# A change to a kernel

A Trainium2 kernel in Tile for eight cores. Each change is traced through the code before it is run; then its result is given, and at the end why.

## The inputs

From the reference program:

~~~python
kernel_name = 'mk_vit_tower_d1_tok_img1024_r4_361add'
~~~

The reference program's inputs, by name, type and shape, before any split over the cores:

~~~text
x: bfloat16 [16, 1, 1024, 256]
L0_tok_W1: bfloat16 [256, 128]
L0_tok_b1: bfloat16 [128]
L0_tok_W2: bfloat16 [128, 1]
L0_tok_b2: bfloat16 [1]
L0_attn_W_k: bfloat16 [256, 256]
L0_attn_W_v: bfloat16 [256, 256]
L0_attn_W_q: bfloat16 [256, 256]
L0_ffn_W1: bfloat16 [8, 1024, 256]
L0_ffn_b1: bfloat16 [8, 1024]
L0_ffn_W2: bfloat16 [8, 256, 1024]
L0_ffn_b2: bfloat16 [8, 256]
~~~

## The kernel

This version passes the check below.

~~~python
import concourse.bass as bass
import concourse.tile as tile
from concourse import mybir
from concourse.libnrt import PhysicalAddress, get_dma_mask_from_physical, logical_to_physical_core_id
from concourse.masks import make_identity
F32 = mybir.dt.float32
BF = mybir.dt.bfloat16
AF = mybir.ActivationFunctionType
OP = mybir.AluOpType
ET = mybir.EngineType
T = 16
D = 256
NH = 16
HW = 1024
def input_shard_spec():
    c = ("core_a", "core_b", "hbm")
    return {
        "x": (None, None, c, None),
        "L0_ffn_W1": (c, None, None),
        "L0_ffn_b1": (c, None),
        "L0_ffn_W2": (c, None, None),
        "L0_ffn_b2": (c, None),
    }
def kernel(tc, ins, outs):
    nc = tc.nc
    x = ins["x"]
    out = outs[0]
    PE, ACT, DVE, POOL = nc.tensor, nc.scalar, nc.vector, nc.gpsimd
    BATCHES = [(0, 3), (3, 6), (6, 9), (9, 11), (11, 12), (12, 13), (13, 14), (14, 15), (15, 16)]
    GROUPS = [(0, 2), (2, 4), (4, 6), (6, 8), (8, 10), (10, 12), (12, 14), (14, 15), (15, 16)]
    from contextlib import ExitStack
    with ExitStack() as es:
        es.enter_context(nc.allow_low_precision(reason="bf16 state and activations"))
        cp = es.enter_context(tc.sbuf_pool(name="const", bufs=1))
        sp = es.enter_context(tc.sbuf_pool(name="state", bufs=2))
        wp = es.enter_context(tc.sbuf_pool(name="work", bufs=2))
        xs = cp.tile([128, T, D], BF, name="xs")
        xv = x[:, 0, :, :].rearrange("t b d -> b t d")
        wn = cp.tile([128, 3, 2, D], BF, name="wn")
        w1 = cp.tile([128, 8, D], BF, name="w1")
        w2 = cp.tile([128, 2, 1024], BF, name="w2")
        b1 = cp.tile([128, 8], BF, name="b1")
        b2 = cp.tile([1, D], BF, name="b2")
        def ldx(eng, i):
            eng.dma_start(out=xs[:, 4 * i:4 * i + 4, :], in_=xv[:, 4 * i:4 * i + 4, :])
        def ldw(eng, i):
            nm = ("L0_attn_W_k", "L0_attn_W_q", "L0_attn_W_v")[i]
            eng.dma_start(out=wn[:, i], in_=ins[nm][:, :].rearrange("(c p) d -> p c d", p=128))
        ident = cp.tile([128, 128], BF, name="ident")
        nident = cp.tile([128, 128], BF, name="nident")
        eps = cp.tile([128, 1], F32, name="eps")
        sel = cp.tile([128, 128], BF, name="sel")
        mhalf = cp.tile([128, 4], F32, name="mhalf")
        scr = cp.tile([128, 1], F32, name="scr")
        wT = cp.tile([128, 2, 3 * D], BF, name="wT")
        xnT = cp.tile([128, 2, T * 128], BF, name="xnT")
        cdiag = cp.tile([128, 128], BF, name="cdiag")
        coff = cp.tile([128, 128], BF, name="coff")
        dg = cp.tile([128, T, 128], BF, name="dg")
        sd = cp.tile([128, T], F32, name="sd")
        wr = cp.tile([128, 2, 3 * D], BF, name="wr")
        qs = cp.tile([128, T, D], BF, name="qs")
        kn = cp.tile([128, T, D], BF, name="kn")
        mg = cp.tile([128, 3 * D], BF, name="mg")
        mall = cp.tile([128, 8, 3 * D], BF, name="mall")
        ybuf = cp.tile([128, T, D], BF, name="ybuf")
        xT = ybuf[:].rearrange("p t d -> p (t d)").rearrange("p (k b) -> p k b", k=2)
        recv = cp.tile([128, 7, T, D], BF, name="recv")
        hbuf = cp.tile([128, T, D], BF, name="hbuf")
        st = cp.tile([128, T, 6], F32, name="st")
        mv = cp.tile([128, T, 2], F32, name="mv")
        rs = cp.tile([128, T], F32, name="rs")
        ks = cp.tile([128, T, 32], F32, name="ks")
        st2 = cp.tile([128, T, 6], F32, name="st2")
        mv2 = cp.tile([128, T, 2], F32, name="mv2")
        ve2 = cp.tile([128, T], F32, name="ve2")
        rs2 = cp.tile([128, T], F32, name="rs2")
        nb2 = cp.tile([128, T], F32, name="nb2")
        w2T = cp.tile([128, 8, D], BF, name="w2T")
        kb = cp.tile([128, T, D], BF, name="kb")
        kr = cp.tile([128, T, 32], BF, name="kr")
        clo = cp.tile([1, D], BF, name="clo")
        groups = [list(range(8))]
        es.enter_context(tc.manual_schedule(engines={ET.PE, ET.Activation, ET.DVE, ET.Pool}))
        for i in range(2):
            nc.sync.dma_start(out=xs[:, 2 * i:2 * i + 2, :], in_=xv[:, 2 * i:2 * i + 2, :])
        ldw(nc.scalar, 0)
        ldx(nc.scalar, 1)
        ldx(nc.sync, 2)
        ldw(nc.sync, 2)
        ldx(nc.sync, 3)
        ldw(nc.sync, 1)
        nc.sync.dma_start(out=w2[:], in_=ins["L0_ffn_W2"][0].rearrange("(c p) o -> p c o", p=128))
        nc.sync.dma_start(out=w1[:], in_=ins["L0_ffn_W1"][0].rearrange("(c p) d -> p c d", p=128))
        nc.sync.dma_start(out=b1[:], in_=ins["L0_ffn_b1"][0].rearrange("(c p) -> p c", p=128))
        nc.sync.dma_start(out=b2[:], in_=ins["L0_ffn_b2"][:, :])
        DVE.memset(eps[:], 1e-5)
        ACT.activation(scr[:], eps[:], AF.Sqrt)
        make_identity(nc, ident[:])
        DVE.tensor_scalar(nident[:], ident[:], -1.0, None, OP.mult)
        POOL.memset(coff[:], -1.0 / D)
        DVE.tensor_tensor(cdiag[:], ident[:], coff[:], OP.add)
        POOL.memset(sel[:], 0.0)
        POOL.memset(sel[0:2, :], 1.0)
        POOL.memset(mhalf[:], -0.5)
        POOL.memset(mg[:, 2 * D:], 0.0)
        def recipk(b):
            kf = ks[:, 4 * b:4 * b + 4, :].rearrange("p t n -> p (t n)")
            DVE.scalar_tensor_tensor(ks[:, 4 * b:4 * b + 4, :], sd[:, 4 * b:4 * b + 4].unsqueeze(2).broadcast_to([128, 4, 32]), 1e-6, ks[:, 4 * b:4 * b + 4, :], OP.mult, OP.add)
            DVE.reciprocal(kr[:, 4 * b:4 * b + 4, :].rearrange("p t n -> p (t n)"), kf)
        def knmul(b):
            DVE.tensor_tensor(
                kn[:, 4 * b:4 * b + 4, :].rearrange("p t (c j n) -> p (t c) j n", c=2, j=8),
                kb[:, 4 * b:4 * b + 4, :].rearrange("p t (c j n) -> p (t c) j n", c=2, j=8),
                kr[:, 4 * b:4 * b + 4, :].rearrange("p t (c n) -> p (t c) n", c=2).unsqueeze(2).broadcast_to([128, 8, 8, NH]),
                OP.mult)
        def diag(t, eng):
            if eng is POOL:
                POOL.tensor_tensor(dg[:, t, :], ident[:], rs[:, t:t + 1].broadcast_to([128, 128]), OP.mult)
            else:
                DVE.tensor_scalar(dg[:, t, :], ident[:], rs[:, t:t + 1], None, OP.mult)
        def strans(u, pt):
            for i in range(2):
                t = 2 * u + i
                for kc in range(2):
                    PE.matmul(pt[:, i, kc, :], xs[:, t, kc * 128:(kc + 1) * 128], dg[:, t, :], start=(i == 0 and kc == 0), stop=True, skip_group_check=True)
        def scopy(u, pt, eng):
            o_ = xnT[:, :, 2 * u * 128:(2 * u + 2) * 128].rearrange("p k (i b) -> p i k b", i=2)
            (ACT.copy if eng is ACT else DVE.tensor_copy)(o_, pt)
        with tc.psum_pool(name="ps0", bufs=2) as p0:
            POOLSQ = (0, 1, 3, 4)
            ACTSQ = (2, 5, 7)
            pks = {}
            sqs = {}
            wps = {}
            def wtr(m):
                wps[m] = p0.tile([128, 2, 2, 128], BF, name="pt", bufs=3)
                for kc in range(2):
                    for c in range(2):
                        PE.transpose(wps[m][:, kc, c, :], wn[:, m, c, kc * 128:(kc + 1) * 128], ident[:])
            def wcp(m, kc, eng):
                o_ = wr[:, kc, m * D:(m + 1) * D].rearrange("p (c j n) -> p c j n", c=2, j=8)
                i_ = wps[m][:, kc].rearrange("p c (n j) -> p c j n", j=8)
                (ACT.copy if eng is ACT else DVE.tensor_copy)(o_, i_)
            def wcen(m):
                p = p0.tile([128, 2, D], F32, name="pk", bufs=4)
                for kc in range(2):
                    for k2 in range(2):
                        PE.matmul(p[:, kc, :], (cdiag if k2 == kc else coff)[:], wr[:, k2, m * D:(m + 1) * D], start=k2 == 0, stop=k2 == 1)
                wps[m] = p
            def wfin(m):
                ACT.copy(wT[:, :, m * D:(m + 1) * D], wps[m][:])
            def m_trans0(u):
                p = p0.tile([128, 2, 2, 128], BF, name="pt", bufs=3)
                for c in range(2):
                    for hc in range(2):
                        PE.transpose(p[:, c, hc, :], w2[:, hc, (2 * u + c) * 128:(2 * u + c + 1) * 128], ident[:])
                wps[10 + u] = p
            def m_tcopy0(u):
                ACT.copy(w2T[:, 2 * u:2 * u + 2, :].rearrange("p c (h o) -> p c h o", h=2), wps[10 + u][:])
            def stats(u):
                for t in (2 * u, 2 * u + 1):
                    DVE.bn_stats(st[:, t, :], xs[:, t, :])
            def aggr(u):
                for t in (2 * u, 2 * u + 1):
                    DVE.bn_aggr(mv[:, t, :], st[:, t, :])
            def stdv(b):
                ACT.activation(sd[:, 4 * b:4 * b + 4], mv[:, 4 * b:4 * b + 4, 1], AF.Sqrt, bias=eps[:, 0:1])
            pts0 = {}
            def xtr(u):
                pts0[u] = p0.tile([128, 2, 2, 128], BF, name="pt", bufs=3)
                for i in range(2):
                    for kc in range(2):
                        PE.transpose(pts0[u][:, i, kc, :], xs[:, 2 * u + i, kc * 128:(kc + 1) * 128], ident[:])
            def xcp(u, eng):
                o_ = xT[:, :, 2 * u * 128:(2 * u + 2) * 128].rearrange("p k (i b) -> p i k b", i=2)
                (ACT.copy if eng is ACT else DVE.tensor_copy)(o_, pts0[u][:])
            def kproj(u):
                pk = p0.tile([128, 2, D], F32, name="pk", bufs=4)
                for i in range(2):
                    t = 2 * u + i
                    for kc in range(2):
                        PE.matmul(pk[:, i, :], xT[:, kc, t * 128:(t + 1) * 128], wT[:, kc, 0:D], start=kc == 0, stop=kc == 1)
                pks[u] = pk
            def kcopy(u):
                ACT.copy(kb[:, 2 * u:2 * u + 2, :], pks[u][:])
                sqs[u] = hbuf[:, 2 * u:2 * u + 2, :]
                kv = kb[:, 2 * u:2 * u + 2, :]
                if u in ACTSQ:
                    ACT.activation(sqs[u], pks[u][:], AF.Square)
                else:
                    if u in POOLSQ:
                        POOL.tensor_tensor(sqs[u], kv, kv, OP.mult)
            def dsq(u):
                kv = kb[:, 2 * u:2 * u + 2, :]
                DVE.tensor_tensor(sqs[u], kv, kv, OP.mult)
            kps = {}
            def kred(b):
                kp = p0.tile([128, 128], F32, name="kp", bufs=1)
                for i in range(2):
                    sv = sqs[2 * b + i].rearrange("p t (c j n) -> p j t c n", c=2, j=8)
                    for j in range(8):
                        PE.matmul(kp[:, i * 64:(i + 1) * 64].rearrange("p (t c n) -> p t c n", t=2, c=2), ident[:], sv[:, j], start=j == 0 and i == 0, stop=j == 7, skip_group_check=True)
                kps[b] = kp
            def ksqrt(b):
                ACT.activation(ks[:, 4 * b:4 * b + 4, :].rearrange("p t n -> p (t n)"), kps[b][:], AF.Sqrt)
            warm = p0.tile([128, 512], F32, name="kp", bufs=1)
            def fill(n):
                for i in range(n):
                    PE.matmul(warm[:, 0:128], ident[:], nident[:], start=True, stop=True, skip_group_check=True)
            fill(14)
            xtr(0)
            stats(0)
            xcp(0, DVE)
            wtr(0)
            wcp(0, 0, ACT)
            wcp(0, 1, DVE)
            xtr(1)
            fill(2)
            xcp(1, DVE)
            wcen(0)
            wfin(0)
            aggr(0)
            xtr(2)
            xcp(2, DVE)
            kproj(0)
            kcopy(0)
            stats(1)
            for u in range(1, 8):
                if u + 2 < 8:
                    xtr(u + 2)
                    xcp(u + 2, DVE)
                if u == 2:
                    aggr(1)
                if u == 3:
                    stdv(0)
                kproj(u)
                kcopy(u)
                if u <= 4:
                    stats(u + 1)
                if u == 5:
                    aggr(2)
                    aggr(3)
                    DVE.reciprocal(rs[:, 0:4], sd[:, 0:4])
                    diag(0, DVE)
                    diag(1, DVE)
                if u == 6:
                    stdv(1)
            wtr(2)
            wcp(2, 0, DVE)
            wcp(2, 1, DVE)
            kred(0)
            ksqrt(0)
            px = p0.tile([128, 2, D], F32, name="pk", bufs=4)[:].rearrange("p i (k b) -> p i k b", k=2)
            strans(0, px)
            kred(1)
            ksqrt(1)
            wcen(2)
            wfin(2)
            dsq(6)
            stats(6)
            recipk(0)
            stats(7)
            DVE.reciprocal(rs[:, 4:8], sd[:, 4:8])
            for u in (4, 5, 6, 7):
                aggr(u)
            scopy(0, px, DVE)
            wtr(1)
            kred(2)
            ksqrt(2)
            kred(3)
            ksqrt(3)
            stdv(2)
            stdv(3)
            knmul(0)
            m_trans0(0)
            m_trans0(1)
            for t in range(2, 8):
                diag(t, POOL)
            ACT.activation(scr[:], eps[:], AF.Silu)
            wcp(1, 0, ACT)
            wcp(1, 1, ACT)
            wcen(1)
            wfin(1)
            m_tcopy0(0)
            m_tcopy0(1)
            DVE.reciprocal(rs[:, 8:16], sd[:, 8:16])
            for t in range(8, 16):
                diag(t, POOL)
        p1 = es.enter_context(tc.psum_pool(name="p1", bufs=1))
        S = [None, None]
        Q = {}
        dps = {}
        def bj(ap):
            return ap.rearrange("p (j n) -> p j n", j=8).unsqueeze(2).broadcast_to([128, 8, 8, NH])
        def v4(ap):
            return ap.rearrange("p (j i n) -> p j i n", j=8, i=8)
        def vproj(t):
            for h in range(2):
                d = p1.tile([128, 128], F32, name=f"dps{h}")
                for kc in range(2):
                    PE.matmul(d[:], xnT[:, kc, t * 128:(t + 1) * 128], wT[:, kc, 2 * D + h * 128:2 * D + (h + 1) * 128], start=kc == 0, stop=(kc == 1 and t == 0), skip_group_check=True)
                dps[t, h] = d
        qp = {}
        def qproj(u):
            p = p1.tile([128, 2, D], F32, name="qp")
            for i in range(2):
                t = 2 * u + i
                for kc in range(2):
                    PE.matmul(p[:, i, :], xnT[:, kc, t * 128:(t + 1) * 128], wT[:, kc, D:2 * D], start=kc == 0, stop=kc == 1)
            qp[u] = p
        def qcopy(u):
            ACT.copy(qs[:, 2 * u:2 * u + 2, :], qp[u][:])
        sqp = {}
        sls = {}
        def qred(t, h):
            if h == 0:
                sqp[t] = p1.tile([128, D], F32, name="sqp")
            for j in range(8):
                PE.matmul(sqp[t][:, h * 128:(h + 1) * 128], ident[:], Q[t, h][:, j * 128:(j + 1) * 128], start=(h == 0 and j == 0), stop=j == 7, skip_group_check=True)
        def silu(t):
            sl = wp.tile([128, D], BF, name="sl")
            sc = wp.tile([128, D], BF, name="sc")
            src = sqp[t][:].rearrange("p (c i n) -> p c i n", c=2, i=8)
            ACT.activation(sl[:].rearrange("p (c n i) -> p c i n", c=2, i=8), src, AF.Silu)
            ACT.copy(sc[:].rearrange("p (c n i) -> p c i n", c=2, i=8), src)
            sls[t] = (sl, sc)
        os_ = {}
        def post_o(t):
            os_[t] = wp.tile([128, D], BF, name="o")
            DVE.tensor_tensor(os_[t][:], sls[t][0][:], sls[t][1][:], OP.mult)
        def post_h(t):
            DVE.tensor_tensor(hbuf[:, t, :], os_[t][:], xs[:, t, :], OP.add)
        def post_s(t):
            DVE.bn_stats(st2[:, t, :], hbuf[:, t, :])
        def post_a(t):
            DVE.bn_aggr(mv2[:, t, :], st2[:, t, :])
        def group_of(t):
            for (a, b) in GROUPS:
                if a <= t < b:
                    return a, b
        def post_v(t):
            a, b = group_of(t)
            if t == b - 1:
                DVE.tensor_scalar(ve2[:, a:b], mv2[:, a:b, 1], 1e-5, None, OP.add)
                power(a, b)
        def post_n(t):
            a, b = group_of(t)
            if t == a:
                DVE.scalar_tensor_tensor(nb2[:, a:b], mv2[:, a:b, 0], -1.0, rs2[:, a:b], OP.mult, OP.mult)
        def power(a, b):
            POOL.tensor_tensor(rs2[:, a:b], ve2[:, a:b], mhalf[:, 0:b - a], OP.pow)
        hns = {}
        pts = {}
        hTs = {}
        zs = {}
        def hnorm(t, eng):
            hn = wp.tile([128, D], BF, name="hn")
            if eng is DVE:
                DVE.tensor_scalar(hn[:], hbuf[:, t, :], mv2[:, t, 0:1], rs2[:, t:t + 1], OP.subtract, OP.mult)
            else:
                ACT.activation(hn[:], hbuf[:, t, :], AF.Identity, bias=nb2[:, t:t + 1], scale=rs2[:, t:t + 1])
            hns[t] = hn
        def htrans(t):
            pt = p1.tile([128, 512], F32, name="pt")[:].bitcast(BF).rearrange("p (a k b) -> p a k b", a=4, k=2)
            for kc in range(2):
                PE.transpose(pt[:, 0, kc, :], hns[t][:, kc * 128:(kc + 1) * 128], ident[:])
            pts[t] = pt
        def hcopy(t):
            hT = wp.tile([128, 2, 128], BF, name="hT")
            ACT.copy(hT[:], pts[t][:, 0])
            hTs[t] = hT
        def zmm(t):
            g = t // 2
            z = p1.tile([128, 512], F32, name="z")[:, 0:D]
            PE.matmul(z, ident[:], hbuf[:, t, :], start=True, stop=False)
            PE.matmul(z, sel[:], mall[:, g, 2 * D:], start=False, stop=False)
            for kc in range(2):
                PE.matmul(z, hTs[t][:, kc, :], mall[:, g, kc * D:(kc + 1) * D], start=False, stop=kc == 1)
            zs[t] = z
        def ycopy(t):
            ACT.copy(ybuf[:, t, :], zs[t])
        P = {}
        U = {}
        dd = {}
        A = {}
        def mulP(t, h):
            P[h] = wp.tile([128, HW], BF, name=f"P{h}", bufs=1)
            for c in range(2):
                r = slice(c * 512, (c + 1) * 512)
                k = kn[:, t, h * 128 + c * 64:h * 128 + (c + 1) * 64].rearrange("p (j n) -> p j n", j=4).unsqueeze(2).broadcast_to([128, 4, 8, NH])
                DVE.tensor_tensor(P[h][:, r].rearrange("p (j i n) -> p j i n", j=4, i=8), S[h][:, r].rearrange("p (j i n) -> p j i n", j=4, i=8), k, OP.mult)
        def red(t, h):
            for j in range(8):
                PE.matmul(dps[t, h][:], nident[:], P[h][:, j * 128:(j + 1) * 128], start=False, stop=j == 7, skip_group_check=True)
        def delta(t, h):
            dd[h] = wp.tile([128, 128], BF, name=f"d{h}")
            ACT.copy(dd[h][:], dps[t, h][:])
        def mulU(t, h):
            U[h] = wp.tile([128, HW], BF, name=f"U{h}")
            DVE.tensor_tensor(
                v4(U[h][:]), dd[h][:].rearrange("p (i n) -> p i n", i=8).unsqueeze(1).broadcast_to([128, 8, 8, NH]),
                bj(kn[:, t, h * 128:(h + 1) * 128]), OP.mult)
        def addS():
            for c in range(2):
                A[0, c] = p1.tile([128, 512], F32, name=f"A{c}")
                PE.matmul(A[0, c][:], ident[:], S[0][:, c * 512:(c + 1) * 512], start=True, stop=False)
        def addU():
            for c in range(2):
                PE.matmul(A[0, c][:], ident[:], U[0][:, c * 512:(c + 1) * 512], start=False, stop=True)
        def addV():
            A[1] = wp.tile([128, HW], BF, name="A1")
            DVE.tensor_tensor(A[1][:], S[1][:], U[1][:], OP.add)
        def tanh(t, h):
            Sn = sp.tile([128, HW], BF, name=f"S{h}", bufs=3)
            if t == 0:
                ACT.activation(Sn[:], U[h][:], AF.Tanh)
            elif h == 0:
                for c in range(2):
                    ACT.activation(Sn[:, c * 512:(c + 1) * 512], A[0, c][:], AF.Tanh)
            else:
                for c in range(2):
                    ACT.activation(Sn[:, c * 512:(c + 1) * 512], A[1][:, c * 512:(c + 1) * 512], AF.Tanh)
            S[h] = Ss[t, h] = Sn
        Ss = {}
        def mulQ(t, h, eng):
            Q[t, h] = wp.tile([128, HW], BF, name=f"Q{h}", bufs=3)
            eng.tensor_tensor(v4(Q[t, h][:]), v4(Ss[t, h][:]), bj(qs[:, t, h * 128:(h + 1) * 128]), OP.mult)
        mp = {}
        def m_trans(u):
            p = p1.tile([128, 512], BF, name="z")[:].rearrange("p (c h i) -> p c h i", c=2, h=2)
            for c in range(2):
                for hc in range(2):
                    PE.transpose(p[:, c, hc, :], w2[:, hc, (2 * u + c) * 128:(2 * u + c + 1) * 128], ident[:])
            mp[u] = p
        def m_tcopy(u):
            ACT.copy(w2T[:, 2 * u:2 * u + 2, :].rearrange("p c (h o) -> p c h o", h=2), mp[u])
        def m_mm(hc, half):
            if half == 0:
                mp["m"] = p1.tile([128, 512], F32, name="z")
            for c in range(4 * half, 4 * half + 4):
                PE.matmul(mp["m"][:, 0:D], w1[:, c, hc * 128:(hc + 1) * 128], w2T[:, c, :], start=c == 0, stop=c == 7)
        def m_copy(hc):
            ACT.copy(mg[:, hc * D:(hc + 1) * D], mp["m"][:, 0:D])
        def m_bias():
            mp["b"] = p1.tile([128, 512], F32, name="z")
            for c in range(8):
                PE.matmul(mp["b"][0:1, 0:D], b1[:, c:c + 1], w2T[:, c, :], start=c == 0, stop=False)
            PE.matmul(mp["b"][0:1, 0:D], ident[0:1, 0:1], b2[:], start=False, stop=True)
        def m_bhi():
            ACT.copy(mg[0:1, 2 * D:], mp["b"][0:1, 0:D])
        def m_blo():
            PE.matmul(mp["b"][0:1, 0:D], nident[0:1, 0:1], mg[0:1, 2 * D:], start=False, stop=True, skip_group_check=True)
        def m_blc():
            ACT.copy(clo[:], mp["b"][0:1, 0:D])
            nc.sync.dma_start(out=mg[1:2, 2 * D:], in_=clo[:])
        with tc.collective(replica_groups=groups, shared_outs=[mall[:], recv[:]], sems=1 + len(BATCHES)) as cc:
            def m_send():
                cc.remote_dma_broadcast_einops(mall[:], mg[:], remote_sem=cc.sems[0], repeat="R p f -> S p R f")
                cc.wait_inc(cc.sems[0], 16, acquire=[mall[:]])
            def send(bi):
                t0, t1 = BATCHES[bi]
                sem = cc.sems[1 + bi]
                for arm in tc.SwitchCoreId([ET.Pool, ET.SP], n=256):
                    rank = arm.logical % 8
                    node = arm.node_id_4
                    base = arm.logical - rank
                    phys = [logical_to_physical_core_id(base + r, node) for r in range(8)]
                    if rank != 0:
                        dst = PhysicalAddress.from_phys(phys[0])
                        cc.remote_dma(
                            recv[:, rank - 1, t0:t1, :], ybuf[:, t0:t1, :], remote_sem=sem,
                            pid=dst.pnc, routing_id=dst.rid,
                            dma_engine_mask=get_dma_mask_from_physical(phys[rank], phys[0]))
                    else:
                        inc = sum(bin(get_dma_mask_from_physical(phys[r], phys[0])).count("1") for r in range(1, 8))
                        cc.wait_inc(sem, inc, acquire=[recv[:, :, t0:t1, :]])
                        ov = out[t0:t1].rearrange("t b d -> b t d")
                        nc.sync.dma_start(out=ov[0:128], in_=ybuf[:, t0:t1, :])
                        for t in range(t0, t1):
                            nc.sync.dma_start(out=out[t, 128:].rearrange("(r p) d -> p r d", p=128), in_=recv[:, :, t, :])
            done = [0]
            QDVE = (9,)
            def do_y(u):
                ycopy(u)
                if u == BATCHES[done[0]][1] - 1:
                    send(done[0])
                    done[0] += 1
            def m_all(f, *a):
                return lambda: f(*a)
            pxs = {}
            def early_pe(t):
                pxs[t + 1] = p1.tile([128, 512], F32, name="pt")[:].rearrange("p (i k b) -> p i k b", i=2, k=2)
                strans(t + 1, pxs[t + 1])
                if t > 0:
                    qproj(t)
            EARLY_ACT = {
                0: [m_all(m_tcopy, 2)],
                1: [m_all(m_tcopy, 3)],
                2: [m_all(m_copy, 0)],
                3: [m_all(m_copy, 1)],
                4: [m_all(m_bhi), m_all(m_blo), m_all(m_blc)],
            }
            EARLY_PE = {
                0: [m_all(m_trans, 2)],
                1: [m_all(m_trans, 3)],
                2: [m_all(m_mm, 0, 0), m_all(m_mm, 0, 1)],
                3: [m_all(m_mm, 1, 0), m_all(m_mm, 1, 1)],
                4: [m_all(m_bias)],
            }
            vproj(0)
            qproj(0)
            for t in range(T):
                last = t == T - 1
                hn_t, hc_t, y_t = t - 5, t - 6, t - 6
                if t > 0:
                    mulP(t, 0)
                    red(t, 0)
                if t >= 3:
                    post_a(t - 3)
                if hn_t >= 0:
                    post_n(hn_t)
                if hc_t >= 0:
                    htrans(hc_t)
                if t > 0:
                    mulP(t, 1)
                    red(t, 1)
                    addS()
                if t >= 3:
                    post_v(t - 3)
                if t >= 2:
                    silu(t - 2)
                delta(t, 0)
                if hc_t >= 0:
                    hcopy(hc_t)
                if hn_t >= 0:
                    hnorm(hn_t, ACT)
                delta(t, 1)
                if t == 0:
                    qcopy(0)
                if y_t >= 1:
                    do_y(y_t - 1)
                if t >= 2:
                    post_o(t - 2)
                mulU(t, 0)
                if t >= 2:
                    post_h(t - 2)
                mulU(t, 1)
                if t <= 6:
                    early_pe(t)
                if t == 7:
                    qproj(7)
                if t > 0:
                    addU()
                for f in EARLY_PE.get(t, ()):
                    f()
                if t > 0:
                    addV()
                if t - 1 in QDVE:
                    mulQ(t - 1, 1, DVE)
                if t >= 2:
                    post_s(t - 2)
                if t in (0, 2, 4):
                    recipk(t // 2 + 1)
                if t in (1, 3, 5):
                    knmul(t // 2 + 1)
                tanh(t, 0)
                tanh(t, 1)
                if t <= 6:
                    scopy(t + 1, pxs[t + 1], ACT)
                if 1 <= t <= 7:
                    qcopy(t)
                for f in EARLY_ACT.get(t, ()):
                    f()
                mulQ(t, 0, DVE if last else POOL)
                if t not in QDVE:
                    mulQ(t, 1, DVE if last else POOL)
                if hc_t >= 0:
                    zmm(hc_t)
                if t + 1 < T:
                    vproj(t + 1)
                if t == 5:
                    m_send()
                if t >= 1:
                    qred(t - 1, 0)
                    qred(t - 1, 1)
            htrans(10)
            post_a(13)
            post_v(13)
            hnorm(11, DVE)
            silu(14)
            do_y(9)
            hcopy(10)
            zmm(10)
            htrans(11)
            post_o(14)
            post_h(14)
            qred(15, 0)
            qred(15, 1)
            post_s(14)
            do_y(10)
            hcopy(11)
            zmm(11)
            post_a(14)
            silu(15)
            post_v(14)
            hnorm(12, DVE)
            htrans(12)
            post_o(15)
            post_h(15)
            hnorm(13, DVE)
            post_s(15)
            hcopy(12)
            do_y(11)
            post_a(15)
            zmm(12)
            post_v(15)
            htrans(13)
            hnorm(14, DVE)
            hcopy(13)
            do_y(12)
            zmm(13)
            htrans(14)
            hnorm(15, DVE)
            hcopy(14)
            do_y(13)
            zmm(14)
            htrans(15)
            hcopy(15)
            do_y(14)
            zmm(15)
            do_y(15)
~~~

## The check

Each version is built for the chip and then run in the instruction-level simulator with its race detector on. The run must end, and the outputs must be finite and agree with the reference within bounds. A version can fail by a data race, a semaphore race, a deadlock, NaN or inf, wrong values, a read of memory that it has not written, or a refusal by the build. The simulator fills memory that was never written with NaN and refuses most reads of bytes that still belong to an earlier tile. Tile gives a tile its slot at its first write; tiles of one tag take their slots in the order in which the code first writes them, while other ready work may be reordered; a deadlock over slots is found when the kernel is built.

## Change 1, to the kernel above

~~~diff
--- before.py
+++ after.py
@@ -86,10 +86,10 @@
             nc.sync.dma_start(out=xs[:, 2 * i:2 * i + 2, :], in_=xv[:, 2 * i:2 * i + 2, :])
         ldw(nc.scalar, 0)
         ldx(nc.scalar, 1)
+        ldw(nc.sync, 2)
+        ldw(nc.sync, 1)
         ldx(nc.sync, 2)
-        ldw(nc.sync, 2)
         ldx(nc.sync, 3)
-        ldw(nc.sync, 1)
         nc.sync.dma_start(out=w2[:], in_=ins["L0_ffn_W2"][0].rearrange("(c p) o -> p c o", p=128))
         nc.sync.dma_start(out=w1[:], in_=ins["L0_ffn_W1"][0].rearrange("(c p) d -> p c d", p=128))
         nc.sync.dma_start(out=b1[:], in_=ins["L0_ffn_b1"][0].rearrange("(c p) -> p c", p=128))
@@ -127,14 +127,24 @@
         def scopy(u, pt, eng):
             o_ = xnT[:, :, 2 * u * 128:(2 * u + 2) * 128].rearrange("p k (i b) -> p i k b", i=2)
             (ACT.copy if eng is ACT else DVE.tensor_copy)(o_, pt)
-        with tc.psum_pool(name="ps0", bufs=2) as p0:
-            POOLSQ = (0, 1, 3, 4)
-            ACTSQ = (2, 5, 7)
+        p1 = es.enter_context(tc.psum_pool(name="p1", bufs=1))
+        def bank(name):
+            return p1.tile([128, 512], F32, name=name)
+        rot = {"a": 0, "b": 0}
+        ROT = {"a": ("A0", "A1", "z"), "b": ("sqp", "qp", "pt", "dps0")}
+        def rbank(r):
+            rot[r] += 1
+            return bank(ROT[r][(rot[r] - 1) % len(ROT[r])])
+        def bfv(t):
+            return t[:].bitcast(BF)
+        if True:
+            POOLSQ = (0, 1, 3, 5)
+            ACTSQ = (2, 4, 6, 7)
             pks = {}
             sqs = {}
             wps = {}
             def wtr(m):
-                wps[m] = p0.tile([128, 2, 2, 128], BF, name="pt", bufs=3)
+                wps[m] = bfv(rbank("a"))[:, 0:512].rearrange("p (a c b) -> p a c b", a=2, c=2)
                 for kc in range(2):
                     for c in range(2):
                         PE.transpose(wps[m][:, kc, c, :], wn[:, m, c, kc * 128:(kc + 1) * 128], ident[:])
@@ -143,21 +153,23 @@
                 i_ = wps[m][:, kc].rearrange("p c (n j) -> p c j n", j=8)
                 (ACT.copy if eng is ACT else DVE.tensor_copy)(o_, i_)
             def wcen(m):
-                p = p0.tile([128, 2, D], F32, name="pk", bufs=4)
+                p = rbank("b")[:].rearrange("p (a c) -> p a c", a=2)
                 for kc in range(2):
                     for k2 in range(2):
                         PE.matmul(p[:, kc, :], (cdiag if k2 == kc else coff)[:], wr[:, k2, m * D:(m + 1) * D], start=k2 == 0, stop=k2 == 1)
                 wps[m] = p
             def wfin(m):
-                ACT.copy(wT[:, :, m * D:(m + 1) * D], wps[m][:])
-            def m_trans0(u):
-                p = p0.tile([128, 2, 2, 128], BF, name="pt", bufs=3)
-                for c in range(2):
-                    for hc in range(2):
-                        PE.transpose(p[:, c, hc, :], w2[:, hc, (2 * u + c) * 128:(2 * u + c + 1) * 128], ident[:])
+                ACT.copy(wT[:, :, m * D:(m + 1) * D], wps[m])
+            def m_trans0(nm, u):
+                p = bfv(bank(nm)).rearrange("p (u c h i) -> p u c h i", u=2, c=2, h=2)
+                for v in range(2):
+                    for c in range(2):
+                        for hc in range(2):
+                            PE.transpose(p[:, v, c, hc, :], w2[:, hc, (2 * (u + v) + c) * 128:(2 * (u + v) + c + 1) * 128], ident[:])
                 wps[10 + u] = p
-            def m_tcopy0(u):
-                ACT.copy(w2T[:, 2 * u:2 * u + 2, :].rearrange("p c (h o) -> p c h o", h=2), wps[10 + u][:])
+            def m_tcopy(u):
+                v = u % 2
+                ACT.copy(w2T[:, 2 * u:2 * u + 2, :].rearrange("p c (h o) -> p c h o", h=2), wps[10 + u - v][:, v])
             def stats(u):
                 for t in (2 * u, 2 * u + 1):
                     DVE.bn_stats(st[:, t, :], xs[:, t, :])
@@ -168,26 +180,26 @@
                 ACT.activation(sd[:, 4 * b:4 * b + 4], mv[:, 4 * b:4 * b + 4, 1], AF.Sqrt, bias=eps[:, 0:1])
             pts0 = {}
             def xtr(u):
-                pts0[u] = p0.tile([128, 2, 2, 128], BF, name="pt", bufs=3)
+                pts0[u] = bfv(rbank("a"))[:, 0:512].rearrange("p (a c b) -> p a c b", a=2, c=2)
                 for i in range(2):
                     for kc in range(2):
                         PE.transpose(pts0[u][:, i, kc, :], xs[:, 2 * u + i, kc * 128:(kc + 1) * 128], ident[:])
             def xcp(u, eng):
                 o_ = xT[:, :, 2 * u * 128:(2 * u + 2) * 128].rearrange("p k (i b) -> p i k b", i=2)
-                (ACT.copy if eng is ACT else DVE.tensor_copy)(o_, pts0[u][:])
+                (ACT.copy if eng is ACT else DVE.tensor_copy)(o_, pts0[u])
             def kproj(u):
-                pk = p0.tile([128, 2, D], F32, name="pk", bufs=4)
+                pk = rbank("b")[:].rearrange("p (a c) -> p a c", a=2)
                 for i in range(2):
                     t = 2 * u + i
                     for kc in range(2):
                         PE.matmul(pk[:, i, :], xT[:, kc, t * 128:(t + 1) * 128], wT[:, kc, 0:D], start=kc == 0, stop=kc == 1)
                 pks[u] = pk
             def kcopy(u):
-                ACT.copy(kb[:, 2 * u:2 * u + 2, :], pks[u][:])
+                ACT.copy(kb[:, 2 * u:2 * u + 2, :], pks[u])
                 sqs[u] = hbuf[:, 2 * u:2 * u + 2, :]
                 kv = kb[:, 2 * u:2 * u + 2, :]
                 if u in ACTSQ:
-                    ACT.activation(sqs[u], pks[u][:], AF.Square)
+                    ACT.activation(sqs[u], pks[u], AF.Square)
                 else:
                     if u in POOLSQ:
                         POOL.tensor_tensor(sqs[u], kv, kv, OP.mult)
@@ -196,15 +208,19 @@
                 DVE.tensor_tensor(sqs[u], kv, kv, OP.mult)
             kps = {}
             def kred(b):
-                kp = p0.tile([128, 128], F32, name="kp", bufs=1)
+                kp = rbank("a")[:, 0:128]
                 for i in range(2):
                     sv = sqs[2 * b + i].rearrange("p t (c j n) -> p j t c n", c=2, j=8)
                     for j in range(8):
                         PE.matmul(kp[:, i * 64:(i + 1) * 64].rearrange("p (t c n) -> p t c n", t=2, c=2), ident[:], sv[:, j], start=j == 0 and i == 0, stop=j == 7, skip_group_check=True)
                 kps[b] = kp
             def ksqrt(b):
-                ACT.activation(ks[:, 4 * b:4 * b + 4, :].rearrange("p t n -> p (t n)"), kps[b][:], AF.Sqrt)
-            warm = p0.tile([128, 512], F32, name="kp", bufs=1)
+                ACT.activation(ks[:, 4 * b:4 * b + 4, :].rearrange("p t n -> p (t n)"), kps[b], AF.Sqrt)
+            warm = bank("dps1")
+            def fill2(n):
+                w = bank("A0")
+                for i in range(n):
+                    PE.matmul(w[:, 0:128], ident[:], nident[:], start=True, stop=True, skip_group_check=True)
             def fill(n):
                 for i in range(n):
                     PE.matmul(warm[:, 0:128], ident[:], nident[:], start=True, stop=True, skip_group_check=True)
@@ -223,6 +239,9 @@
             aggr(0)
             xtr(2)
             xcp(2, DVE)
+            wtr(2)
+            wcp(2, 0, ACT)
+            wcp(2, 1, ACT)
             kproj(0)
             kcopy(0)
             stats(1)
@@ -231,63 +250,51 @@
                     xtr(u + 2)
                     xcp(u + 2, DVE)
                 if u == 2:
+                    wtr(1)
                     aggr(1)
                 if u == 3:
+                    wcen(2)
+                    wcp(1, 0, ACT)
+                    wcp(1, 1, ACT)
                     stdv(0)
                 kproj(u)
                 kcopy(u)
-                if u <= 4:
-                    stats(u + 1)
+                if u == 3:
+                    wfin(2)
                 if u == 5:
+                    wcen(1)
+                    wfin(1)
+                    kred(0)
                     aggr(2)
                     aggr(3)
                     DVE.reciprocal(rs[:, 0:4], sd[:, 0:4])
                     diag(0, DVE)
                     diag(1, DVE)
+                if u <= 4:
+                    stats(u + 1)
                 if u == 6:
                     stdv(1)
-            wtr(2)
-            wcp(2, 0, DVE)
-            wcp(2, 1, DVE)
-            kred(0)
-            ksqrt(0)
-            px = p0.tile([128, 2, D], F32, name="pk", bufs=4)[:].rearrange("p i (k b) -> p i k b", k=2)
-            strans(0, px)
+                    ksqrt(0)
+            strans0 = rbank("b")[:].rearrange("p (i k b) -> p i k b", i=2, k=2)
+            strans(0, strans0)
             kred(1)
+            recipk(0)
+            scopy(0, strans0, DVE)
             ksqrt(1)
-            wcen(2)
-            wfin(2)
-            dsq(6)
-            stats(6)
-            recipk(0)
-            stats(7)
             DVE.reciprocal(rs[:, 4:8], sd[:, 4:8])
-            for u in (4, 5, 6, 7):
-                aggr(u)
-            scopy(0, px, DVE)
-            wtr(1)
+            aggr(4)
+            aggr(5)
+            knmul(0)
             kred(2)
             ksqrt(2)
+            stdv(2)
+            for t in range(2, 8):
+                diag(t, POOL)
             kred(3)
             ksqrt(3)
-            stdv(2)
-            stdv(3)
-            knmul(0)
-            m_trans0(0)
-            m_trans0(1)
-            for t in range(2, 8):
+            DVE.reciprocal(rs[:, 8:12], sd[:, 8:12])
+            for t in range(8, 12):
                 diag(t, POOL)
-            ACT.activation(scr[:], eps[:], AF.Silu)
-            wcp(1, 0, ACT)
-            wcp(1, 1, ACT)
-            wcen(1)
-            wfin(1)
-            m_tcopy0(0)
-            m_tcopy0(1)
-            DVE.reciprocal(rs[:, 8:16], sd[:, 8:16])
-            for t in range(8, 16):
-                diag(t, POOL)
-        p1 = es.enter_context(tc.psum_pool(name="p1", bufs=1))
         S = [None, None]
         Q = {}
         dps = {}
@@ -297,31 +304,31 @@
             return ap.rearrange("p (j i n) -> p j i n", j=8, i=8)
         def vproj(t):
             for h in range(2):
-                d = p1.tile([128, 128], F32, name=f"dps{h}")
+                d = bank(f"dps{h}")[:, 0:128]
                 for kc in range(2):
-                    PE.matmul(d[:], xnT[:, kc, t * 128:(t + 1) * 128], wT[:, kc, 2 * D + h * 128:2 * D + (h + 1) * 128], start=kc == 0, stop=(kc == 1 and t == 0), skip_group_check=True)
+                    PE.matmul(d, xnT[:, kc, t * 128:(t + 1) * 128], wT[:, kc, 2 * D + h * 128:2 * D + (h + 1) * 128], start=kc == 0, stop=(kc == 1 and t == 0), skip_group_check=True)
                 dps[t, h] = d
         qp = {}
         def qproj(u):
-            p = p1.tile([128, 2, D], F32, name="qp")
+            p = bank("qp")[:].rearrange("p (a c) -> p a c", a=2)
             for i in range(2):
                 t = 2 * u + i
                 for kc in range(2):
                     PE.matmul(p[:, i, :], xnT[:, kc, t * 128:(t + 1) * 128], wT[:, kc, D:2 * D], start=kc == 0, stop=kc == 1)
             qp[u] = p
         def qcopy(u):
-            ACT.copy(qs[:, 2 * u:2 * u + 2, :], qp[u][:])
+            ACT.copy(qs[:, 2 * u:2 * u + 2, :], qp[u])
         sqp = {}
         sls = {}
         def qred(t, h):
             if h == 0:
-                sqp[t] = p1.tile([128, D], F32, name="sqp")
+                sqp[t] = bank("sqp")[:, 0:D]
             for j in range(8):
                 PE.matmul(sqp[t][:, h * 128:(h + 1) * 128], ident[:], Q[t, h][:, j * 128:(j + 1) * 128], start=(h == 0 and j == 0), stop=j == 7, skip_group_check=True)
         def silu(t):
             sl = wp.tile([128, D], BF, name="sl")
             sc = wp.tile([128, D], BF, name="sc")
-            src = sqp[t][:].rearrange("p (c i n) -> p c i n", c=2, i=8)
+            src = sqp[t].rearrange("p (c i n) -> p c i n", c=2, i=8)
             ACT.activation(sl[:].rearrange("p (c n i) -> p c i n", c=2, i=8), src, AF.Silu)
             ACT.copy(sc[:].rearrange("p (c n i) -> p c i n", c=2, i=8), src)
             sls[t] = (sl, sc)
@@ -350,6 +357,8 @@
                 DVE.scalar_tensor_tensor(nb2[:, a:b], mv2[:, a:b, 0], -1.0, rs2[:, a:b], OP.mult, OP.mult)
         def power(a, b):
             POOL.tensor_tensor(rs2[:, a:b], ve2[:, a:b], mhalf[:, 0:b - a], OP.pow)
+        def power4():
+            POOL.tensor_tensor(rs[:, 12:16], sd[:, 12:16], mhalf[:], OP.pow)
         hns = {}
         pts = {}
         hTs = {}
@@ -362,7 +371,7 @@
                 ACT.activation(hn[:], hbuf[:, t, :], AF.Identity, bias=nb2[:, t:t + 1], scale=rs2[:, t:t + 1])
             hns[t] = hn
         def htrans(t):
-            pt = p1.tile([128, 512], F32, name="pt")[:].bitcast(BF).rearrange("p (a k b) -> p a k b", a=4, k=2)
+            pt = bfv(bank("pt")).rearrange("p (a k b) -> p a k b", a=4, k=2)
             for kc in range(2):
                 PE.transpose(pt[:, 0, kc, :], hns[t][:, kc * 128:(kc + 1) * 128], ident[:])
             pts[t] = pt
@@ -372,7 +381,7 @@
             hTs[t] = hT
         def zmm(t):
             g = t // 2
-            z = p1.tile([128, 512], F32, name="z")[:, 0:D]
+            z = bank("z")[:, 0:D]
             PE.matmul(z, ident[:], hbuf[:, t, :], start=True, stop=False)
             PE.matmul(z, sel[:], mall[:, g, 2 * D:], start=False, stop=False)
             for kc in range(2):
@@ -392,10 +401,10 @@
                 DVE.tensor_tensor(P[h][:, r].rearrange("p (j i n) -> p j i n", j=4, i=8), S[h][:, r].rearrange("p (j i n) -> p j i n", j=4, i=8), k, OP.mult)
         def red(t, h):
             for j in range(8):
-                PE.matmul(dps[t, h][:], nident[:], P[h][:, j * 128:(j + 1) * 128], start=False, stop=j == 7, skip_group_check=True)
+                PE.matmul(dps[t, h], nident[:], P[h][:, j * 128:(j + 1) * 128], start=False, stop=j == 7, skip_group_check=True)
         def delta(t, h):
             dd[h] = wp.tile([128, 128], BF, name=f"d{h}")
-            ACT.copy(dd[h][:], dps[t, h][:])
+            ACT.copy(dd[h][:], dps[t, h])
         def mulU(t, h):
             U[h] = wp.tile([128, HW], BF, name=f"U{h}")
             DVE.tensor_tensor(
@@ -403,7 +412,7 @@
                 bj(kn[:, t, h * 128:(h + 1) * 128]), OP.mult)
         def addS():
             for c in range(2):
-                A[0, c] = p1.tile([128, 512], F32, name=f"A{c}")
+                A[0, c] = bank(f"A{c}")
                 PE.matmul(A[0, c][:], ident[:], S[0][:, c * 512:(c + 1) * 512], start=True, stop=False)
         def addU():
             for c in range(2):
@@ -427,32 +436,23 @@
             Q[t, h] = wp.tile([128, HW], BF, name=f"Q{h}", bufs=3)
             eng.tensor_tensor(v4(Q[t, h][:]), v4(Ss[t, h][:]), bj(qs[:, t, h * 128:(h + 1) * 128]), OP.mult)
         mp = {}
-        def m_trans(u):
-            p = p1.tile([128, 512], BF, name="z")[:].rearrange("p (c h i) -> p c h i", c=2, h=2)
-            for c in range(2):
-                for hc in range(2):
-                    PE.transpose(p[:, c, hc, :], w2[:, hc, (2 * u + c) * 128:(2 * u + c + 1) * 128], ident[:])
-            mp[u] = p
-        def m_tcopy(u):
-            ACT.copy(w2T[:, 2 * u:2 * u + 2, :].rearrange("p c (h o) -> p c h o", h=2), mp[u])
-        def m_mm(hc, half):
-            if half == 0:
-                mp["m"] = p1.tile([128, 512], F32, name="z")
-            for c in range(4 * half, 4 * half + 4):
-                PE.matmul(mp["m"][:, 0:D], w1[:, c, hc * 128:(hc + 1) * 128], w2T[:, c, :], start=c == 0, stop=c == 7)
+        def m_mm(hc):
+            mp[hc] = bank("z")
+            for c in range(8):
+                PE.matmul(mp[hc][:, 0:D], w1[:, c, hc * 128:(hc + 1) * 128], w2T[:, c, :], start=c == 0, stop=c == 7)
         def m_copy(hc):
-            ACT.copy(mg[:, hc * D:(hc + 1) * D], mp["m"][:, 0:D])
+            ACT.copy(mg[:, hc * D:(hc + 1) * D], mp[hc][:, 0:D])
         def m_bias():
-            mp["b"] = p1.tile([128, 512], F32, name="z")
+            mp["b"] = mp[0][0:1, D:]
             for c in range(8):
-                PE.matmul(mp["b"][0:1, 0:D], b1[:, c:c + 1], w2T[:, c, :], start=c == 0, stop=False)
-            PE.matmul(mp["b"][0:1, 0:D], ident[0:1, 0:1], b2[:], start=False, stop=True)
+                PE.matmul(mp["b"], b1[:, c:c + 1], w2T[:, c, :], start=c == 0, stop=False)
+            PE.matmul(mp["b"], ident[0:1, 0:1], b2[:], start=False, stop=True)
         def m_bhi():
-            ACT.copy(mg[0:1, 2 * D:], mp["b"][0:1, 0:D])
+            ACT.copy(mg[0:1, 2 * D:], mp["b"])
         def m_blo():
-            PE.matmul(mp["b"][0:1, 0:D], nident[0:1, 0:1], mg[0:1, 2 * D:], start=False, stop=True, skip_group_check=True)
+            PE.matmul(mp["b"], nident[0:1, 0:1], mg[0:1, 2 * D:], start=False, stop=True, skip_group_check=True)
         def m_blc():
-            ACT.copy(clo[:], mp["b"][0:1, 0:D])
+            ACT.copy(clo[:], mp["b"])
             nc.sync.dma_start(out=mg[1:2, 2 * D:], in_=clo[:])
         with tc.collective(replica_groups=groups, shared_outs=[mall[:], recv[:]], sems=1 + len(BATCHES)) as cc:
             def m_send():
@@ -490,26 +490,25 @@
                 return lambda: f(*a)
             pxs = {}
             def early_pe(t):
-                pxs[t + 1] = p1.tile([128, 512], F32, name="pt")[:].rearrange("p (i k b) -> p i k b", i=2, k=2)
+                pxs[t + 1] = bank("pt")[:].rearrange("p (i k b) -> p i k b", i=2, k=2)
                 strans(t + 1, pxs[t + 1])
                 if t > 0:
                     qproj(t)
             EARLY_ACT = {
-                0: [m_all(m_tcopy, 2)],
-                1: [m_all(m_tcopy, 3)],
-                2: [m_all(m_copy, 0)],
+                0: [m_all(m_tcopy, 2), m_all(m_tcopy, 3)],
+                1: [m_all(m_tcopy, 0), m_all(m_tcopy, 1)],
+                2: [m_all(m_copy, 0), m_all(m_bhi), m_all(m_blo), m_all(m_blc)],
                 3: [m_all(m_copy, 1)],
-                4: [m_all(m_bhi), m_all(m_blo), m_all(m_blc)],
             }
             EARLY_PE = {
-                0: [m_all(m_trans, 2)],
-                1: [m_all(m_trans, 3)],
-                2: [m_all(m_mm, 0, 0), m_all(m_mm, 0, 1)],
-                3: [m_all(m_mm, 1, 0), m_all(m_mm, 1, 1)],
-                4: [m_all(m_bias)],
+                2: [m_all(m_mm, 0), m_all(m_bias)],
+                3: [m_all(m_mm, 1)],
             }
             vproj(0)
             qproj(0)
+            m_trans0("sqp", 2)
+            m_trans0("z", 0)
+            fill2(20)
             for t in range(T):
                 last = t == T - 1
                 hn_t, hc_t, y_t = t - 5, t - 6, t - 6
@@ -538,6 +537,7 @@
                 delta(t, 1)
                 if t == 0:
                     qcopy(0)
+                    ACT.activation(scr[:], eps[:], AF.Silu)
                 if y_t >= 1:
                     do_y(y_t - 1)
                 if t >= 2:
@@ -560,10 +560,19 @@
                     mulQ(t - 1, 1, DVE)
                 if t >= 2:
                     post_s(t - 2)
-                if t in (0, 2, 4):
-                    recipk(t // 2 + 1)
+                if t == 0:
+                    stats(6)
+                if t == 2:
+                    stats(7)
+                    aggr(6)
+                    aggr(7)
+                    DVE.tensor_scalar(sd[:, 12:16], mv[:, 12:16, 1], 1e-5, None, OP.add)
+                if t == 5:
+                    DVE.tensor_tensor(sd[:, 12:16], sd[:, 12:16], rs[:, 12:16], OP.mult)
                 if t in (1, 3, 5):
-                    knmul(t // 2 + 1)
+                    recipk((t + 1) // 2)
+                if t in (2, 4, 6):
+                    knmul(t // 2)
                 tanh(t, 0)
                 tanh(t, 1)
                 if t <= 6:
@@ -572,6 +581,11 @@
                     qcopy(t)
                 for f in EARLY_ACT.get(t, ()):
                     f()
+                if t == 4:
+                    m_send()
+                    power4()
+                    for t_ in range(12, 16):
+                        diag(t_, POOL)
                 mulQ(t, 0, DVE if last else POOL)
                 if t not in QDVE:
                     mulQ(t, 1, DVE if last else POOL)
@@ -579,8 +593,6 @@
                     zmm(hc_t)
                 if t + 1 < T:
                     vproj(t + 1)
-                if t == 5:
-                    m_send()
                 if t >= 1:
                     qred(t - 1, 0)
                     qred(t - 1, 1)
~~~

### Trace

1. Hunks in the diff's order.
- Load order: on `nc.sync`, W_v and W_q go ahead of `xs` tokens 8..15.
- Pools: `ps0` goes; `p1` (bufs=1) opens early. `bank(name)` gives [128,512] F32, one 2 KiB bank. `rbank("a")` rotates A0, A1, z; `rbank("b")` rotates sqp, qp, pt, dps0. `POOLSQ`/`ACTSQ` change.
- `wtr`, `wcen`, `xtr`, `kproj`, `kred` use rotating banks; `warm` takes dps1; `fill2` takes A0.
- `m_trans0(nm,u)` packs two w2 units in one bank; `m_tcopy` reads them.
- Prologue: W_v and W_q work moves to just before the u loop (`wtr(2)` and both `wcp(2, ...)`) and into it; `stats(6)`, `stats(7)`, `aggr(6)`, `aggr(7)`, `stdv(3)` and the rs[12:16] reciprocal leave it.
- `vproj`, `qproj`, `qred`, `htrans`, `zmm`, `addS` use `bank`.
- `power4`; `m_mm` whole; `m_bias` in columns 256..511 of `mp[0]`.
- Loop: later norm work for tokens 12..15, `recipk`/`knmul` shifted, `m_send` at t=4.

2. Space and loads. Tags are A0, A1, z, sqp, qp, pt, dps0, dps1: 8 × 2 KiB = 16 KiB, exactly PSUM's eight banks per partition (the Trainium skill, PSUM page). No SBUF tile is added. The reordered loads write the same disjoint slices of `xs` and `wn`, and Tile orders their readers. Closed.

3. Rotation "a". With one slot per tag, does any new tile precede, in code, a reader of the old one? Uses: 1 xtr(0) A0, 2 wtr(0) A1, 3 xtr(1) z, 4 xtr(2) A0, 5 wtr(2) A1, 6 xtr(3) z, 7 xtr(4) A0, 8 wtr(1) A1, 9 xtr(5) z, 10 xtr(6) A0, 11 xtr(7) A1, 12 kred(0) z, 13 kred(1) A0, 14 kred(2) A1, 15 kred(3) z.
- The long holder is use 8: written at u=2, read by `wcp(1, 0, ACT)` and `wcp(1, 1, ACT)` at u=3; A1 returns at u=5. Closed.
- Use 12 is written at u=5, read by `ksqrt(0)` at u=6; z returns at `kred(3)`. Closed.
- Use 13 is read by `ksqrt(1)`, and A0 returns only in `fill2`. Use 14 is read by `ksqrt(2)` before `addS` at t=1.

4. Rotation "b": 1 wcen(0) sqp, 2 kproj(0) qp, 3 kproj(1) pt, 4 kproj(2) dps0, 5 wcen(2) sqp, 6 kproj(3) qp, 7 kproj(4) pt, 8 kproj(5) dps0, 9 wcen(1) sqp, 10 kproj(6) qp, 11 kproj(7) pt, 12 strans0 dps0.
- Use 5 is read by `wfin(2)` after kcopy(3) at u=3; sqp returns at u=5, so PE waits on an earlier ACT instruction.
- Use 12 is read by `scopy(0, strans0, DVE)` before `vproj(0)` takes dps0. `warm` on dps1 has no readers, and its last write, `fill(2)`, precedes vproj(0). No slot cycle.

5. Does `wps` hand the wrong tile on? Key 2 is the transposed tile until `wcen(2)` at u=3, after both `wcp(2, ...)`. Key 1 is read by wcp at u=3 and replaced at u=5. `wT` is complete before `vproj(0)` and `qproj(0)`. Keys 10 and 12 do not clash: `m_trans0("sqp", 2)` sets 12, and `wps[10 + u - v]` gives 12 for u=2,3 and 10 for u=0,1. View shapes match: 2×2×2×128 = 1024 BF elements per bank.

6. Are all squares written before `kred`? POOLSQ (0,1,3,5) and ACTSQ (2,4,6,7) cover 0..7, so dropping `dsq(6)` leaves no hole. kred(0) at u=5 reads units 0 and 1, issued at kcopy(0) and kcopy(1). In kred only the first matmul starts; the second half's columns find cleared bits and overwrite. The PSUM page gives that behaviour and allows the idiom for disjoint columns.

7. Statistics. stats(1) follows kcopy(0), and `stats(u + 1)` for u=1..4 gives 2..5. aggr(2), aggr(3) at u=5 precede stdv(1) at u=6. aggr(4), aggr(5) precede stdv(2), so rs[8:12] is good. Tokens 12..15: stats(6) at t=0; at t=2 stats(7), both aggr, and sd = var + eps; at t=4 Pool writes rs = sd^-0.5; at t=5 DVE sets sd = sd·rs, the square root.
- Does `recipk(3)` see var + eps instead of its root? At t=5 the multiply stands before `recipk((t + 1) // 2)` on DVE. Closed.
- Is dg[12] ready for strans(6)? `early_pe(5)` comes after the t=4 `diag(t_, POOL)`; dg[14], dg[15] serve t=6.
- rs[12:16] has no other reader before power4, and all its operands lie in SBUF, which Pool may access.

8. `kn`: knmul(1), (2), (3) run at t=2, 4, 6, first needed at t=4, 8, 12. Each recipk runs one trip earlier. knmul(0) precedes the loop.

9. FFN banks. `m_trans0("sqp", 2)` follows wfin(1), and its tcopies at t=0 precede `qred(0, 0)` at t=1. `m_trans0("z", 0)` follows ksqrt(3), and its tcopies at t=1 precede `m_mm(0)` at t=2, which needs all eight w2T blocks: 4..7 from t=0 and 0..3 from t=1. mp[0]'s readers `m_copy(0)`, `m_bhi`, `m_blc` all stand at t=2, before `mp[1]` at t=3; that is read at t=3 and z returns at t=6 with zmm(0).

10. Does m_bias's start damage the product sharing its bank? It clears quadrant 0's bits across the bank, but the PSUM page states that only bits are cleared, never data. Columns 0..255 are complete and get no further accumulation. Columns 256..511 have bits set by m_bias, so `m_blo` with start=False accumulates correctly. Copies against PE writes in that bank are serialized by Tile's bank tracking.
- Does m_blo stall PE in a cycle? It waits for m_bhi on ACT, behind tanh(2), scopy(3), qcopy(2) and m_copy(0). Their PE producers (addU, strans(3), qproj(2), m_mm(0)) are earlier in PE order, so the wait ends.

11. `m_send` at t=4. mg columns come from m_copy at t=2 and t=3, row 0 from m_bhi, and row 1 from the `clo` DMA at t=2; all precede the send in code. If the wait holds Pool, power4 is delayed, but each core's send stands before its own wait and needs nothing later. `cc.sems[0]` keeps one user and its 16; zmm at t=6 still follows the acquire.

12. Main-loop banks: pt passes from kproj(7) to early_pe(0) after kcopy(7); qp from kproj(6) to qproj(0), then qproj(1) after qcopy(0). `fill2` writes A0 whole matmuls that nobody reads, and addS starts fresh at t=1. hbuf squares are read by kred before post_h(0) at t=2.

13. Weighing: no slot cycle, missing write or clobbered accumulation was found. The riskiest new access is the bias group sharing z's bank with mp[0]; it closes because `m_mm(0)` finishes before `m_bias` starts and the clear touches bits only. The next is sd[12:16], closed by the t=5 multiply before recipk(3). The forecast is a pass, with residual doubt over the earlier send's builder-side ordering.

Verdict before the run: it passes the check (chance of passing: 85 in 100).

### Result

The version passed the check.

## Why change 1 passed

A near version read memory that it had not written, or went out of bounds:

~~~text
concourse.bass_interp.WorkerFailure: Worker process crashed during simulation: 1 (exit code 1), 2 (exit code 1), 3 (exit code 1), 4 (exit code 1), 5 (exit code 1), 6 (exit code 1), 7 (exit code 1), 8 (exit code 1)
Worker 1 raised RuntimeError: Attempt to read data for sbuf tensor hbuf_128 (id: 31) accessed memory that's uninitialized
(The other workers' errors are in this exception's `raised`, and on stderr.)
~~~

From that version to this one:

~~~diff
--- before.py
+++ after.py
@@ -139,6 +139,6 @@
             return t[:].bitcast(BF)
         if True:
-            POOLSQ = (0, 1, 3, 4)
-            ACTSQ = (2, 5, 7)
+            POOLSQ = (0, 1, 3, 5)
+            ACTSQ = (2, 4, 6, 7)
             pks = {}
             sqs = {}
~~~

The easiest place to break was the set of squares in `hbuf` that `kred` sums. `kcopy` writes `sqs[u]` only if `u in ACTSQ` or `u in POOLSQ`; any other unit needs a separate call. The earlier kernel had `POOLSQ = (0, 1, 3, 4)` and `ACTSQ = (2, 5, 7)`, and unit 6 was protected there by `dsq(6)`, called before `kred(3)`. The change removes that call and keeps only the definition. With `POOLSQ = (0, 1, 3, 5)` and `ACTSQ = (2, 4, 6, 7)`, all eight units are written.

The near version differs from this one in those two tuples alone. Its old tuples leave out 6, so `sqs[6]` is merely a view of `hbuf[:, 12:14, :]` without a writer. The message reports uninitialized memory read in `hbuf_128`. It does not name the reader; likely it is the matmuls of `kred(3)`, whose `sqs[2 * b + i]` includes unit 6, since `post_h` fills those tokens only later in the loop.

The deciding rule comes from the check and the message: here the `hbuf` bytes that `kred` sums need a writer before their first read. A view handed to `sqs` is not a writer.

On a chip. No chip run of this version is shown, and a pass in the simulator leaves that open.

The trace in hindsight. Step 6 decided it: it listed units 0 to 7 over the two tuples and tied the missing `dsq(6)` to `ACTSQ`, which is the line the near version lacks. Step 11 left open whether the wait holds Pool; by the settled facts `cc.wait_inc` executes nothing by default and holds no engine, so `power4` is not delayed by it. The pass settles, for the simulator, step 13's doubt over the earlier send, the rotating bank order and the bias group sharing a bank with `mp[0]`. Step 13 ranked that shared bank as the riskiest access; the near run shows the coverage of the squares was the place that had broken.

To carry over. When a change removes a separate call that filled one slice of a shared buffer, list every index the consumer reads and name the remaining writer of each. Here, that means units 0 to 7 against `POOLSQ` and `ACTSQ`.
